# A change to a kernel

A Trainium2 kernel in Tile. Each change is traced through the code before it is run; then its result is given, and at the end why.

## The inputs

From the reference program:

~~~python
kernel_name = 'mk_seq_postln_d2_jaxref_r8_07a1cf'
~~~

The reference program's inputs, by name, type and shape:

~~~text
L0_attn_x: float32 [2, 1024, 128]
L0_attn_mask: bool [256, 256]
L0_attn_Wq: float32 [128, 128]
L0_attn_Wk: float32 [128, 128]
L0_attn_Wv: float32 [128, 128]
L0_attn_Wout: float32 [128, 128]
L0_ffn_wqkv: float32 [2, 128, 1536]
L0_ffn_q_scale: float32 [2, 64]
L0_ffn_k_scale: float32 [2, 64]
L0_ffn_wo: float32 [2, 512, 128]
L0_ffn_ln_g: float32 [2, 128]
L0_ffn_ln_b: float32 [2, 128]
L0_ffn_w1: float32 [2, 128, 682]
L0_ffn_b1: float32 [2, 682]
L0_ffn_w2: float32 [2, 341, 128]
L0_ffn_b2: float32 [2, 128]
L1_attn_Wq: float32 [2, 128, 128]
L1_attn_Wk: float32 [128, 128]
L1_attn_Wv: float32 [128, 128]
L1_attn_Wo: float32 [128, 256]
L1_ffn_gate_w: float32 [128, 8]
L1_ffn_fc_w: float32 [8, 128, 512]
L1_ffn_proj_w: float32 [8, 512, 128]
~~~

## The kernel

This version passes the check below. Parts that the changes do not touch are left out, as marked.

~~~python
from contextlib import ExitStack
import concourse.bass as bass
import concourse.tile as tile
from concourse import mybir
from concourse._compat import with_exitstack
F32 = mybir.dt.float32
AF = mybir.ActivationFunctionType
ALU = mybir.AluOpType
AX = mybir.AxisListType
P = 128
B = 2
T = 1024
D = 128
NBLK = 2
NT = 4
EPS = 1e-5
MASKED = -1.0e30
C_ID, C_SH, C_CARRY, C_BAND, C_BAND0, C_CAUSAL, C_REV, C_ONE = (
    0, 128, 256, 384, 512, 640, 768, 776,
)
C_TRI, C_ONES, C_REG, C_LE, C_CAP, C_J, C_DEST, C_DUMP = (
    777, 905, 1033, 1041, 1105, 1121, 1143, 1175,
)
E = 8
REGION = 32
ROWS = B * T
GROUPS = 4
SOON = 3
PARTS = (9, 8, 22)
TILES = sum(PARTS)
W = D + 16
C_ALL = C_DUMP + TILES
@with_exitstack
def transformer_kernel(ctx: ExitStack, tc: tile.TileContext, a, out):
    nc = tc.nc
    blocks = [(b, hf) for hf in range(NBLK) for b in range(B)]
    cp = ctx.enter_context(tc.tile_pool(name="const", bufs=1))
    xp = ctx.enter_context(tc.tile_pool(name="x", bufs=3))
    sp = ctx.enter_context(tc.tile_pool(name="small", bufs=3))
    cst = cp.tile([P, C_ALL], F32, name="cst")
    nc.sync.dma_start(cst[:, :C_BAND], a["cst"][:, :C_BAND])
    x = {}
    for b, hf in blocks:
        x[b, hf] = xp.tile([P, NT, D], F32, tag=f"x{b}{hf}", name=f"x0_{b}{hf}")
    for hf in range(NBLK):
# ... lines 46 to 48 left out
    wa = cp.tile([P, 4, D], F32, name="wa")
    for n, w in enumerate(("Wq", "Wk", "Wv", "Wout")):
        nc.scalar.dma_start(wa[:, n, :], a[w])
    for hf in range(NBLK):
# ... lines 53 to 64 left out
    neghalf = cp.tile([P, 1], F32, name="neghalf")
    nc.vector.memset(neghalf, -0.5)
    def transpose_tiles(ps, src, n):
        for i in range(n):
            nc.tensor.transpose(ps[:, i * P : (i + 1) * P], src(i), ident)
    def norm_tiles(n):
        return (
            sp.tile([P, n, 6], F32, tag="ln_st", name="ln_st"),
            sp.tile([P, n, 2], F32, tag="ln_mv", name="ln_mv"),
            sp.tile([P, n], F32, tag="ln_rs", name="ln_rs"),
        )
    def norm_stats(y, tiles, which):
        for i in which:
            nc.vector.bn_stats(tiles[0][:, i, :], y[:, i, :])
        for i in which:
            nc.vector.bn_aggr(tiles[1][:, i, :], tiles[0][:, i, :])
    def norm_power(tiles, n):
        _, mv, rs = tiles
        nc.gpsimd.tensor_scalar_add(rs, mv[:, :, 1], EPS)
        nc.gpsimd.tensor_tensor(rs, rs, neghalf.to_broadcast([P, n]), ALU.pow)
        return mv, rs
    def norm_factors(y, n):
        tiles = norm_tiles(n)
        norm_stats(y, tiles, range(n))
        return norm_power(tiles, n)
    def norm_apply(o, y, factors, which):
        mv, rs = factors
        for i in which:
            nc.vector.tensor_scalar(
                o[:, i, :], y[:, i, :], mv[:, i, 0:1], rs[:, i : i + 1], ALU.subtract, ALU.mult
            )
    AHEAD = 5
    def first_attention(pool, pool2, psm, loads, ws, tab):
        def ring(name):
            return psm.tile([P, 512], F32, tag="ring", bufs=8, name=name)
        UNITS, LATE = 16, 16 + AHEAD
        vps, kts = [], []
        for n in range(3):
            kt = pool.tile([P, T], F32, name=f"kTb{n}")
# ... lines 104 to 106 left out
        for n in range(4):
            qm = pool.tile([P, 512], F32, name=f"qm{n}")
            nc.vector.memset(qm, 0.0)
            qms.append(qm)
        for b in range(B):
            vp = pool.tile([P, 8, 16, 32], F32, name=f"vp{b}")
# ... lines 113 to 115 left out
        def heads(tile):
            return tile.rearrange("(h r) t -> h r t", r=32)
        def prepare_x(b, hf):
            if hf == 0:
                xTs[b] = pool2.tile([P, T], F32, tag="xT", name=f"xT{b}", bufs=1)
                zs[b] = pool2.tile([P, 8, D], F32, tag="z", name=f"z{b}", bufs=1)
                alls[b] = [
                    pool.tile([P, T], F32, tag=f"all{n}", name=f"all{n}{b}") for n in range(2)
                ]
            ps = ring("ps_xT")
            transpose_tiles(ps, lambda i: x[b, hf][:, i, :], 4)
            part = xTs[b][:, hf * 512 : (hf + 1) * 512]
            (nc.vector.tensor_copy if hf else nc.scalar.copy)(part, ps)
        def project(b, hf, n):
            ps = ring("ps_qk")
            part = slice(hf * 512, (hf + 1) * 512)
            nc.tensor.matmul(ps, wa[:, n, :], xTs[b][:, part], start=True, stop=True)
            if n == 0:
                nc.scalar.activation(alls[b][n][:, part], ps, AF.Copy, scale=8.0 ** -0.5)
            else:
                nc.vector.tensor_copy(alls[b][n][:, part], ps)
        def spread(u):
            b, g = divmod(u, 4)
            qa, qb = (qms[(2 * u + hf) % 4] for hf in range(2))
            for h in (1, 3, 0, 2):
                rows, to = slice(32 * g + 8 * h, 32 * g + 8 * h + 8), slice(32 * h, 32 * h + 8)
                nc.sync.dma_start(qa[to, :], alls[b][0][rows, :512])
                (nc.sync if u else nc.scalar).dma_start(kts[u % 3][to, :], alls[b][1][rows, :])
            for h in range(4):
                rows, to = slice(32 * g + 8 * h, 32 * g + 8 * h + 8), slice(32 * h, 32 * h + 8)
                nc.sync.dma_start(qb[to, :], alls[b][0][rows, 512:])
        def keep_q(m):
            qs[m] = pool2.tile([P, 512], F32, tag="q", name=f"q{m}", bufs=5)
            nc.gpsimd.tensor_copy(qs[m], qms[m % 4])
        def prepare_values(b, hf):
            ps = ring("ps_v")
            for i in range(4):
                t = hf * 4 + i
                nc.tensor.matmul(
                    ps[:, i * P : (i + 1) * P], xTs[b][:, t * P : (t + 1) * P], wa[:, 2, :],
                    start=True, stop=True,
                )
            nc.vector.tensor_copy(
                vps[b][:, hf * 4 : hf * 4 + 4, :, 0:8].rearrange("p t h d -> p (t h) d"),
                ps.rearrange("p (n d) -> p n d", d=8),
            )
        mxs, nms = {}, {}
        def max_score(m, h, j):
            q, k = qms[m % 4], kts[m // 2 % 3]
            if h == 0 and j == 0:
                mxs[m] = pool2.tile([P, 4, 4, 2], F32, tag="mx", name=f"mx{m}")
# ... lines 167 to 173 left out
            mx = mxs[m]
            return lambda: nc.vector.reduce_max(mx[:, head, qt, kh : kh + 1], s, axis=AX.X)
        def max_row(m):
            nm = pool2.tile([P, 16], F32, tag="nm", name=f"nm{m}")
            nc.vector.tensor_reduce(
                nm, mxs.pop(m).rearrange("p h t k -> p (h t) k"), AX.X, ALU.max, negate=True
            )
            nms[m] = nm
        def max_shift(m):
            ps = ring("ps_nm")
            nc.tensor.transpose(ps[:16, :P], nms.pop(m), ident)
            row = pool2.tile([16, P], F32, tag="row", name=f"row{m}")
            nc.scalar.copy(row, ps[:16, :P])
            nc.sync.dma_start(
                heads(qs[m])[:, 8:9, :].rearrange("h r (t c) -> h r t c", c=P), row
            )
        prs, avs = {}, {}
        def exp_score(m, h, j):
            q, k = qs[m], kts[m // 2 % 3]
            kt, head = h // 2, (h + 1) % 2 + 2 * j
            if h % 2 == 0 and j == 0:
                prs[m, kt] = pool2.tile([P, 4, 512], F32, tag="pr", name="pr", bufs=3)
            s = ring("s_exp")
            nc.tensor.matmul(
                s, k[32 * head : 32 * head + 32, kt * P : (kt + 1) * P],
                q[32 * head : 32 * head + 32, :], start=True, stop=True,
            )
            pr = prs[m, kt]
            return lambda: nc.scalar.activation(pr[:, head, :], s, AF.Exp)
        def values(m, kt, alone):
            g = m // 2 % 4
# ... lines 205 to 211 left out
            if kt == 0:
                avs[m] = pool2.tile([P, 512], F32, tag="av", name="av")
                (nc.vector.tensor_copy if alone else nc.scalar.copy)(avs[m], ps)
            elif alone:
                nc.vector.tensor_add(avs[m], avs[m], ps)
            else:
                part = pool2.tile([P, 512], F32, tag="avp", name="avp")
                nc.scalar.copy(part, ps)
                nc.gpsimd.tensor_add(avs[m], avs[m], part)
        def divide(m):
            b, g = divmod(m // 2, 4)
            qh = m % 2
            av = avs.pop(m)
            ps = ring("ps_av")
            transpose_tiles(ps, lambda i: av[:, i * P : (i + 1) * P], 4)
            psv = ps.rearrange("p (t h d) -> p t h d", t=4, h=4)
            rd = sp.tile([P, 4, 4], F32, tag="rd", name="rd")
# ... lines 229 to 237 left out
        def finish_z(b, hf):
            if hf == 0:
                zTs[b] = pool2.tile([P, T], F32, tag="xT", name=f"zT{b}", bufs=1)
            ps = ring("ps_zT")
            transpose_tiles(ps, lambda i: zs[b][:, hf * 4 + i, :], 4)
            nc.scalar.copy(zTs[b][:, hf * 512 : (hf + 1) * 512], ps)
        def finish_out(b, hf):
# ... lines 245 to 251 left out
            y = xp.tile([P, NT, D], F32, tag="y", bufs=2, name=f"y{b}{hf}")
# ... lines 253 to 256 left out
            xn = xp.tile([P, NT, D], F32, tag=f"x{b}{hf}", name=f"x1_{b}{hf}")
            finished[b, hf] = xn, y, norm_tiles(NT)
        def finish_stats(b, hf, which):
            xn, y, tiles = finished[b, hf]
            norm_stats(y, tiles, which)
            if which[-1] == NT - 1:
                finished[b, hf] = xn, y, norm_power(tiles, NT)
        def finish_norm(b, hf, which):
            xn, y, factors = finished[b, hf]
            norm_apply(xn, y, factors, which)
            x[b, hf] = xn
        also = {}
        def at(step, f, *args):
            also.setdefault(step, []).append((f, args))
        prepares = [(prepare_x, 0), (prepare_x, 1)]
        prepares += [(project, hf, n) for n, hf in ((1, 0), (1, 1), (0, 0), (0, 1))]
        for u in range(1, UNITS // 2):
            at(32 * u - 20, spread, u)
            for hf in range(2):
                at(32 * u - 4 + 2 * hf, keep_q, 2 * u + hf)
        for i, (f, *args) in enumerate(prepares):
            at(16 * 8 - 44 + 2 * i, f, 1, *args)
        for hf in range(2):
            at(16 * 8 + 4 + 2 * hf, prepare_values, 1, hf)
        for m in range(UNITS):
# ... lines 282 to 284 left out
            if m % 8 == 7:
# ... lines 286 to 289 left out
                pieces += [(finish_norm, hf, h) for hf in range(2) for h in halves]
                for i, (f, *args) in enumerate(pieces):
                    at(LATE + 16 * m + 23 + 4 * i, f, m // 8, *args)
        for i, load in enumerate(loads):
            at(24 + 2 * i, load)
        for t in range(8):
# ... lines 296 to 301 left out
        for hf in range(2):
            prepare_values(0, hf)
        LAG = 2
        due = [(LATE + 16 * m + 2 * kt + 1 + LAG, m, kt) for m in range(UNITS) for kt in range(8)]
        END, LAST = 16 * UNITS, LATE + 16 * UNITS
        t = 0
        while t < LAST or due or also:
            pairs = LATE - 1 > t or t > END
            scores = []
            for step in (t, t + 1) if pairs else (t,):
                m, h = divmod(step, 16)
                me, he = divmod(step - LATE, 16)
# ... lines 314 to 318 left out
            for consume in scores:
                consume()
            t += 2 if pairs else 1
            while due and due[0][0] < t:
                _, m, kt = due.pop(0)
# ... lines 324 to 328 left out
    HID = 341
    CH = [(0, 128), (128, 128), (256, 85)]
    def load_local(pool, layer, dma):
# ... lines 332 to 335 left out
        ):
            stays = layer == 1 and name not in ("wqkv", "wo", "sc")
            w[name] = (wl if stays else pool).tile(shape, F32, tag=f"{name}{layer}", name=f"{name}_{layer}")
        dma(w["wqkv"], a["wqkv"][layer])
        for n, s in enumerate(("q_scale", "k_scale")):
            row = a[s][layer : layer + 1, :]
            dma(w["sc"][:, 0, n, :], row.to_broadcast([P, 64]))
# ... lines 343 to 345 left out
        dma(w["w1"], a["w1"][layer])
        for c, (c0, m) in enumerate(CH):
            dma(w["w2"][:m, c, :], a["w2"][layer, c0 : c0 + m, :])
            for n in range(2):
# ... lines 350 to 357 left out
    def feed_forward(pool2, single, double, ws, x1s, lasts, mbufs=1, gbufs=2):
        ffs = {}
        def ff_shift(layer, b, hf):
# ... lines 361 to 368 left out
            else:
                lasts[layer, b] = xp.tile([P, 64], F32, tag="last", name="last", bufs=2)
                nc.gpsimd.tensor_copy(lasts[layer, b], x1[:, 3, 64:128])
            ffs[layer, b, hf] = {"sh": sh}
        def ff_stats(layer, b, hf):
            x1, sh = x1s[layer, b, hf], ffs[layer, b, hf]["sh"]
            h = pool2.tile([P, NT, D], F32, tag="h", name="h", bufs=2)
            nc.gpsimd.tensor_copy(h[:, :, 0:64], x1[:, :, 0:64])
            nc.vector.tensor_copy(h[:, :, 64:128], sh)
            tiles = norm_tiles(NT)
            norm_stats(h, tiles, range(NT))
            ffs[layer, b, hf] = {"h": h, "ln": tiles}
        def ff_power(layer, b, hf):
            f = ffs[layer, b, hf]
            f["ln"] = norm_power(f["ln"], NT)
        def ff_norm(layer, b, hf):
            f = ffs[layer, b, hf]
            norm_apply(f["h"], f["h"], f["ln"], range(NT))
        def ff_turn(layer, b, hf):
            f, w = ffs[layer, b, hf], ws[layer]
            ps = single("ps_hn")
            transpose_tiles(ps, lambda i: f["h"][:, i, :], NT)
            hnT = pool2.tile([P, 512], F32, tag="hnT", name="hnT", bufs=mbufs)
            nc.scalar.activation(hnT, ps, AF.Identity, scale=w["lng"], bias=w["lnb"])
            xb2 = pool2.tile([P, NT, D], F32, tag="xb2", name="xb2", bufs=2)
            nc.gpsimd.tensor_add(xb2, x1s[layer, b, hf], w["b2"].unsqueeze(1).to_broadcast([P, NT, D]))
            f["hnT"], f["xb2"], f["mts"] = hnT, xb2, []
        def ff_in(layer, b, hf, c):
# ... lines 397 to 404 left out
            gl = pool2.tile([P, 512], F32, tag="gl", name="gl", bufs=gbufs)
# ... lines 406 to 408 left out
        def ff_gate(layer, b, hf, c):
            f, w = ffs[layer, b, hf], ws[layer]
            m = CH[c][1]
            ps, gl = f["parts"].pop(c)
            mt = pool2.tile([P, 512], F32, tag=f"mt{c}", name=f"mt{c}", bufs=mbufs)
            nc.vector.scalar_tensor_tensor(
                mt[:m], ps[:m, :512], w["b1"][:m, 0, c : c + 1], gl[:m], ALU.add, ALU.mult
            )
            f["mts"].append(mt)
        def ff_out(layer, b, hf, which):
            f, w = ffs[layer, b, hf], ws[layer]
            ps = f["ps"] = single("ps_w2")
            for i in which:
                for c, (c0, m) in enumerate(CH):
                    nc.tensor.matmul(
                        ps[:, i * P : (i + 1) * P], f["mts"][c][:m, i * P : (i + 1) * P],
                        w["w2"][:m, c, :], start=(c == 0), stop=(c == 2),
                    )
        def ff_add(layer, b, hf, which):
            f = ffs[layer, b, hf]
            if which[0] == 0:
                f["x2"] = xp.tile([P, NT, D], F32, tag=f"x{b}{hf}", name=f"xf_{b}{hf}")
            part = slice(which[0], which[-1] + 1)
            nc.vector.tensor_add(
                f["x2"][:, part], f["ps"].rearrange("p (t d) -> p t d", d=D)[:, part], f["xb2"][:, part]
            )
            if which[-1] == NT - 1:
                x[b, hf] = ffs.pop((layer, b, hf))["x2"]
        return ff_shift, ff_stats, ff_power, ff_norm, ff_turn, ff_in, ff_gate, ff_out, ff_add
    def last_sum(x_in, b, hf):
        y = xp.tile([P, NT, D], F32, tag="y", bufs=2, name=f"yl{b}{hf}")
        nc.gpsimd.tensor_add(y, x[b, hf], x_in[b, hf])
        factors = norm_factors(y, NT)
        def normed():
            xn = xp.tile([P, NT, D], F32, tag=f"x{b}{hf}", name=f"x2_{b}{hf}")
            norm_apply(xn, y, factors, range(NT))
            x[b, hf] = xn
        return normed
    def scale_table(w, tab, t):
        nc.gpsimd.tensor_mul(tab[:, t], tab[:, t], w["sc"])
    def local_layers(pool, pool2, psl, ws, tab):
        def double(name):
            return psl.tile([P, 1024], F32, tag="d", bufs=3, name=name)
        def single(name):
            return psl.tile([P, 512], F32, tag="s", bufs=2, name=name)
        x_in = dict(x)
        tabls = [tab, pool.tile([P, 8, 2, 2, 64], F32, name="tab1")]
        nc.sync.dma_start(tabls[1], a["tab"].rearrange("(t p) a b d -> p t a b d", p=P))
        VB, VH = 6, 5
        vbufs, vhbufs = [], []
        for n in range(VB):
            v = pool.tile([P, 8, 65], F32, name=f"vb{n}")
            nc.gpsimd.memset(v[:, :, 64:65], 1.0)
            vbufs.append(v)
        for n in range(VH):
            vhbufs.append(pool.tile([P, 8, 65], F32, name=f"vh{n}"))
        N = 32
# ... lines 466 to 469 left out
        kcs = [pool.tile([P, 4, 64], F32, name=f"kc{b}") for b in range(B)]
        hTs, x1s, lasts, st = {}, {}, {}, [{} for _ in range(N)]
        def head(layer, b, hf):
            xb = x[b, hf]
            hT = pool2.tile([P, 513], F32, tag="hT", name="hT", bufs=3)
            ps = single("ps_hT")
            transpose_tiles(ps, lambda i: xb[:, i, :], NT)
            nc.scalar.copy(hT[0:64, 0:512], ps[0:64, :])
            nc.vector.tensor_copy(hT[64:128, 1:513], ps[64:128, :])
            if hf == 0:
                nc.gpsimd.memset(hT[64:128, 0:1], 0.0)
            else:
                nc.gpsimd.tensor_copy(hT[64:128, 0:1], hTs[layer, b, 0][64:128, 512:513])
            hTs[layer, b, hf] = hT
            x1s[layer, b, hf] = xp.tile([P, NT, D], F32, tag=f"x{b}{hf}", name=f"xl_{b}{hf}")
        ff_shift, ff_stats, ff_power, ff_norm, ff_turn, ff_in, ff_gate, ff_out, ff_add = feed_forward(
            pool2, single, double, ws, x1s, lasts
        )
        normed = {}
        def sum_up(b, hf):
            normed[b, hf] = last_sum(x_in, b, hf)
        def project(n):
            layer, b, t = tiles[n]
# ... lines 493 to 500 left out
            s["raw"] = pool2.tile([P, 1024], F32, tag="raw", name="raw", bufs=2)
            for k in (1, 0):
                nc.scalar.copy(s["raw"][:, k * 512 : (k + 1) * 512], ps[:, k * 512 : (k + 1) * 512])
        def rotate(n):
            layer, b, t = tiles[n]
            s = st[n]
            s["t1"] = pool2.tile([P, 2, 8, 64], F32, tag="t1", name="t1", bufs=3)
# ... lines 508 to 511 left out
            s["sq"] = pool2.tile([P, 1024], F32, tag="sq", name="sq", bufs=1)
            s["t2"] = pool2.tile([P, 2, 8, 64], F32, tag="t2", name="t2", bufs=2)
# ... lines 514 to 520 left out
        def squares(n):
            nc.scalar.activation(st[n]["sq"], st[n].pop("raw"), AF.Square)
        def project_v(n):
            layer, b, t = tiles[n]
            s = st[n]
            ps = single("ps_v2")
            nc.tensor.matmul(ps, s["hT"], ws[layer]["wqkv"][:, 1024:1536], start=True, stop=True)
            s["v"], s["vh"] = vbufs[n % VB], vhbufs[n % VH]
            s["v_ps"] = ps
        def keep_v(n):
            layer, b, t = tiles[n]
            s = st[n]
            nc.scalar.copy(s["v"][:, :, 0:64], s.pop("v_ps").rearrange("p (h d) -> p h d", d=64))
            if t:
                nc.sync.dma_start(s["vh"][0:64], st[n - 1 if t % NT else n - 5]["v"][64:128])
            else:
                nc.gpsimd.memset(s["vh"][0:64], 0.0)
            nc.sync.dma_start(s["vh"][64:128], s["v"][0:64])
        def factors(n):
            s = st[n]
            rn = s["rn"] = pool2.tile([P, 16], F32, tag="rn", name="rn", bufs=5)
            nc.vector.reduce_sum(rn, s.pop("sq").rearrange("p (h d) -> p h d", d=64), axis=AX.X)
            nc.vector.tensor_scalar_max(rn, rn, 1e-24)
            nc.gpsimd.tensor_tensor(rn, rn, neghalf.to_broadcast([P, 16]), ALU.pow)
        def rotate_sum(n):
            s = st[n]
            rot = s["rot"] = s["t1"].rearrange("p n h d -> p (n h d)")
            nc.vector.tensor_add(rot, rot, s.pop("t2").rearrange("p n h d -> p (n h d)"))
        def scale_k(n):
            s = st[n]
            k = s["t1"][:, 1]
            nc.gpsimd.tensor_mul(k, k, s["rn"][:, 8:16].unsqueeze(2).to_broadcast([P, 8, 64]))
        def transpose_qk(n):
            layer, b, t = tiles[n]
            s = st[n]
            ps = double("ps_rot")
            transpose_tiles(ps, lambda j: s["rot"][:, j * P : (j + 1) * P], 8)
            s["qT"] = pool2.tile([P, 4, P], F32, tag="qT2", name="qT2", bufs=1)
            kT = s["kT"]
            nc.scalar.copy(kT[:, :, 64:192], ps[:, 512:].rearrange("p (c k) -> p c k", c=4))
            nc.scalar.copy(s["qT"].rearrange("p c q -> p (c q)"), ps[:, :512])
        def keys_before(n):
            layer, b, t = tiles[n]
            kT = st[n]["kT"] = pool2.tile([P, 4, 192], F32, tag="kT2", name="kT2", bufs=4)
            if n and tiles[n - 1][2] == NT - 1:
                nc.gpsimd.tensor_copy(kcs[tiles[n - 1][1]], st[n - 1]["kT"][:, :, 128:192])
            if t == NT:
                nc.gpsimd.tensor_copy(kT[:, :, 0:64], kcs[b])
            elif t:
                nc.gpsimd.tensor_copy(kT[:, :, 0:64], st[n - 1]["kT"][:, :, 128:192])
            else:
                nc.gpsimd.memset(kT[:, :, 0:64], 0.0)
        def scores(n):
# ... lines 574 to 586 left out
            pm = s["pm"] = pool2.tile([P, 8, P], F32, tag="pm", name="pm", bufs=3)
            for r in range(2):
                nc.vector.tensor_add(
                    pm[:, 4 * r : 4 * r + 4, :], psv[:, r],
                    (band0 if t == 0 else band).unsqueeze(1).to_broadcast([P, 4, P]),
                )
            nb = s["nb"] = pool2.tile([P, 8], F32, tag="nb", name="nb", bufs=3)
# ... lines 594 to 598 left out
        def exps(n, ks):
            s = st[n]
            for k in ks:
                head = 2 * (k % 4) + k // 4
                nc.scalar.activation(
                    s["pm"][:, k, :], s["pm"][:, k, :], AF.Exp,
                    scale=s["rn"][:, head : head + 1], bias=s["nb"][:, k : k + 1],
                )
        def transpose_p(n):
            s = st[n]
            ps = double("ps_pT")
            transpose_tiles(ps, lambda k: s["pm"][:, k, :], 8)
            pT = s["pT"] = pool2.tile([P, 8, P], F32, tag="pT", name="pT", bufs=1)
            nc.scalar.copy(pT.rearrange("p n q -> p (n q)"), ps)
        def outputs(n):
            s = st[n]
            ps = s["po"] = double("ps_o")
            for r in range(2):
                for c in range(4):
                    for win in range(2):
                        nc.tensor.matmul(
                            ps[64 * win : 64 * win + 64, r * 512 + c * 65 : r * 512 + (c + 1) * 65],
                            s["pT"][:, 4 * r + c, 64 * win : 64 * win + 64],
                            s["v" if win else "vh"][:, 2 * c + r, :],
                            start=True, stop=True,
                        )
        def divide(n):
            s = st[n]
            po = s.pop("po").rearrange("p (r x) -> p r x", r=2)[:, :, :260].rearrange(
                "p r (c d) -> p r c d", d=65
            )
            rs = sp.tile([P, 2, 4], F32, tag="rs", name="rs", bufs=4)
            nc.vector.reciprocal(rs, po[:, :, :, 64])
            o = s["o"] = pool2.tile([P, 4, 2, 64], F32, tag="o", name="o", bufs=2)
            nc.vector.tensor_mul(
                o.rearrange("p c r d -> p r c d"), po[:, :, :, 0:64],
                rs.unsqueeze(3).to_broadcast([P, 2, 4, 64]),
            )
        def transpose_o(n):
            s = st[n]
            ps = single("ps_oT")
            transpose_tiles(ps, lambda c: s["o"][:, c].rearrange("p r d -> p (r d)"), 4)
            oT = s["oT"] = pool2.tile([P, 4, P], F32, tag="oT", name="oT", bufs=1)
            nc.scalar.copy(oT.rearrange("p c q -> p (c q)"), ps)
        def add_out(n):
            layer, b, t = tiles[n]
            s = st[n]
            ps = single("ps_wo")
            for c in range(4):
                nc.tensor.matmul(
                    ps[:, :D], s["oT"][:, c, :], ws[layer]["wo"][:, c, :], start=(c == 0), stop=(c == 3)
                )
            s["wo_ps"] = ps
        def add_x(n):
            layer, b, t = tiles[n]
            nc.vector.tensor_add(
                x1s[layer, b, t // NT][:, t % NT, :], st[n].pop("wo_ps")[:, :D],
                x_at[layer, b, t // NT][:, t % NT, :],
            )
        x_at = {(0, b, hf): x[b, hf] for b in range(B) for hf in range(NBLK)}
        early, turns, mid, post, gap, late = {}, {}, {}, {}, {}, {}
        def at(when, step, f, *args):
            when.setdefault(step, []).append((f, args))
        def do(when, step):
            for f, args in when.pop(step, ()):
                f(*args)
        def next_head(layer, b, hf):
            x_at[layer, b, hf] = x[b, hf]
            head(layer, b, hf)
        for k in range(7):
            block = layer, b, hf = k // 4, k % 2, k // 2 % 2
            ready = 4 * k + 9
            at(late, ready, ff_shift, *block)
            at(late, ready, ff_stats, *block)
            at(early, ready + 1, ff_power, *block)
            at(mid, ready + 1, ff_norm, *block)
            at(gap, ready + 1, ff_turn, *block)
            at(late, ready + 1, ff_in, *block, 0)
            at(early, ready + 2, ff_gate, *block, 0)
            at(turns, ready + 2, ff_in, *block, 1)
            at(mid, ready + 2, ff_gate, *block, 1)
            at(mid, ready + 2, ff_in, *block, 2)
            at(post, ready + 2, ff_gate, *block, 2)
            for n, half in enumerate(((0, 1), (2, 3))):
                at(turns, ready + 3 + n, ff_out, *block, half)
                at(mid, ready + 3 + n, ff_add, *block, half)
            if layer == 0:
                at(turns, ready + 5, next_head, 1, b, hf)
            else:
                at(late, ready + 4, sum_up, b, hf)
                if hf == 0:
                    at(early, ready + 5, lambda b, hf: normed[b, hf](), b, hf)
        for t in range(8):
            at(late, 4 + t, scale_table, ws[1], tabls[1], t)
        for k, (b, hf) in enumerate(blocks):
            if k:
                at(turns, 4 * k - 2, head, 0, b, hf)
            else:
                head(0, b, hf)
        def run(f, n, *args):
            if 0 <= n < N:
                f(n, *args)
        for step in range(N + 6):
# ... lines 702 to 705 left out
            run(add_x, step - 6)
            do(early, step)
            run(transpose_qk, step - 2)
            run(transpose_p, step - 4)
            do(turns, step)
            run(project, step)
            run(rotate, step)
            do(mid, step)
            run(scores, step - 2)
            do(post, step)
            run(exps, step - 3, range(4))
            run(transpose_o, step - 5)
            run(exps, step - 3, range(4, 8))
            run(outputs, step - 4)
            run(divide, step - 4)
            do(gap, step)
            run(squares, step)
            run(project_v, step)
            run(keep_v, step)
            run(add_out, step - 5)
            do(late, step)
        assert not early and not turns and not mid and not post and not gap and not late
        return normed[0, 1], x_in, x1s, lasts
    def second_attention(pool, pool2, poolf, single, double, route, wc, woc, cs, ws, left):
        N = 16
        tiles = [(b, t) for t in range(8) for b in range(B)]
        kTs = {b: pool.tile([P, T], F32, name=f"kTc{b}") for b in range(B)}
        vs = {b: pool.tile([P, 8, D], F32, name=f"vc{b}") for b in range(B)}
        xTs, ys, st = {}, {}, [{} for _ in range(N)]
        def head(b, hf):
            ps = single("ps_xTc")
            transpose_tiles(ps, lambda i: x[b, hf][:, i, :], NT)
            xTs[b, hf] = pool2.tile([P, 512], F32, tag="xTc", name="xTc", bufs=4)
            nc.scalar.copy(xTs[b, hf], ps)
            ys[b, hf] = pool2.tile([P, NT, D], F32, tag="yc", name=f"yc{b}{hf}", bufs=4)
        def project(n):
            b, t = tiles[n]
            hf, i = divmod(t, NT)
            ps = st[n]["ps"] = single("ps_qkv")
            nc.tensor.matmul(
                ps, xTs[b, hf][:, i * P : (i + 1) * P], wc, start=True, stop=True
            )
        def rotate(n):
# ... lines 749 to 752 left out
            t1 = pool2.tile([P, 3, 2, 64], F32, tag="t1c", name="t1c", bufs=2)
            t2 = pool2.tile([P, 3, 2, 64], F32, tag="t2c", name="t2c", bufs=2)
            for k, o in enumerate((t1, t2)):
                nc.vector.tensor_mul(
                    o.rearrange("p n s d -> p (n s) d"), q4,
# ... lines 758 to 760 left out
            rot = s["rot"] = pool2.tile([P, 3, 2, 64], F32, tag="rotc", name="rotc", bufs=2)
            nc.gpsimd.tensor_sub(rot[:, :, 0, :], t1[:, :, 0, :], t2[:, :, 1, :])
            nc.gpsimd.tensor_add(rot[:, :, 1, :], t1[:, :, 1, :], t2[:, :, 0, :])
        def transpose_qk(n):
            b, t = tiles[n]
            s = st[n]
            ps = single("ps_rotc")
            transpose_tiles(ps, lambda k: s["rot"][:, k].rearrange("p s d -> p (s d)"), 3)
            s["qT"] = pool2.tile([P, 2, P], F32, tag="qTc", name="qTc", bufs=3)
            nc.scalar.activation(
                s["qT"].rearrange("p n q -> p (n q)"), ps[:, :256], AF.Copy, scale=float(D) ** -0.5
            )
            nc.scalar.copy(kTs[b][:, t * P : (t + 1) * P], ps[:, 256:384])
# ... lines 774 to 786 left out
        def exps(n):
# ... lines 788 to 790 left out
            s["pc"] = pool2.tile([P, 2, T], F32, tag="pc", name="pc", bufs=2)
            s["sums"] = pool2.tile([P, 2], F32, tag="sumc", name="sumc", bufs=6)
            nmx = pool2.tile([P, 2], F32, tag="nmxc", name="nmxc", bufs=2)
            for k, ps in enumerate(s.pop("sc")):
                nc.vector.tensor_add(ps[:, n_k - P : n_k], ps[:, n_k - P : n_k], causal)
                nc.vector.tensor_reduce(nmx[:, k : k + 1], ps[:, :n_k], AX.X, ALU.max, negate=True)
# ... lines 797 to 800 left out
        def transpose_p(n):
            b, t = tiles[n]
            s = st[n]
            s["pT"] = pool2.tile([P, 8, 2, P], F32, tag="pTc", name="pTc", bufs=2)
            for k0 in range(0, t + 1, 2):
                k1 = min(k0 + 2, t + 1)
                ps = single("ps_pTc")
                transpose_tiles(
                    ps,
                    lambda j: s["pc"][:, j % 2, (k0 + j // 2) * P : (k0 + j // 2 + 1) * P],
                    2 * (k1 - k0),
                )
# ... lines 813 to 815 left out
        def outputs(n):
            b, t = tiles[n]
            s = st[n]
            ot = single("ps_oc")
            for kt in range(t + 1):
                nc.tensor.matmul(
                    ot[:, :256], vs[b][:, kt, :], s["pT"][:, kt].rearrange("p n q -> p (n q)"),
                    start=(kt == 0), stop=(kt == t),
                )
            s["oT"] = pool2.tile([P, 2, P], F32, tag="oTc", name="oTc", bufs=3)
            nc.scalar.copy(s["oT"].rearrange("p n q -> p (n q)"), ot[:, :256])
# ... lines 827 to 843 left out
        def run(f, n, *args):
            if 0 <= n < N:
                f(n, *args)
        def pair(f, p, *args):
            if 0 <= p < N // 2:
                f(p, *args)
        def group(f, g, *args):
            if 0 <= g < SOON:
                f(g, *args)
        norm_before, x_in, x1s, lasts = left
        ff_shift, ff_stats, ff_power, ff_norm, ff_turn, ff_in, ff_gate, ff_out, ff_add = feed_forward(
            poolf, single, double, ws, x1s, lasts, mbufs=2, gbufs=4
        )
        early, late, normed = {}, {}, {}
        def at(when, step, f, *args):
            when.setdefault(step, []).append((f, args))
        def do(when, step):
            for f, args in when.pop(step, ()):
                f(*args)
        def sum_up(b):
            normed[b] = last_sum(x_in, b, 1)
        block = (1, 1, 1)
        at(late, 0, ff_shift, *block)
        at(late, 0, ff_stats, *block)
        at(early, 1, norm_before)
        at(late, 0, ff_power, *block)
        at(early, 1, ff_norm, *block)
        at(late, 1, ff_turn, *block)
        at(late, 1, head, 0, 1)
        for c, step in enumerate((2, 2, 3)):
            at(late, step, ff_in, *block, c)
            at(early, step + 1, ff_gate, *block, c)
        at(late, 4, ff_out, *block, range(NT))
        at(early, 5, ff_add, *block, range(NT))
        at(late, 5, sum_up, 1)
        at(early, 6, lambda: normed[1]())
        at(late, 6, head, 1, 1)
        at(late, 1, route.lay_out)
        for b in range(B):
            head(b, 0)
        def one(step, run_experts):
# ... lines 885 to 889 left out
            run(transpose_qk, step - 1)
            do(early, step)
            if odd:
                pair(route.norm, p)
# ... lines 894 to 917 left out
            if not odd:
                pair(lambda p: route.stats(p, [ys[b, p // NT][:, p % NT, :] for b in range(B)]), p)
            if step == N + 2:
                route.table(1)
# ... lines 922 to 925 left out
            if odd and p % 2 and not end:
                group(route.choose, p // 2)
            do(late, step)
        def rest(run_experts):
            for step in range(FF_STEPS, N + 5):
                one(step, run_experts)
        FF_STEPS = 8
        for step in range(FF_STEPS):
            one(step, None)
        assert not early and not late
        return rest
    class Route:
        def __init__(self, pool, pool2, single, gate, xs):
            self.pool, self.pool2, self.single, self.gate, self.xs = pool, pool2, single, gate, xs
            self.base = pool.tile([P, E], F32, name="base")
            nc.vector.tensor_copy(self.base, cst[:, C_REG : C_REG + E])
            self.tabs = {}
            self.used = pool.tile([P, E + 1], F32, name="used")
# ... lines 944 to 947 left out
            self.oh = [pool.tile([P, 5, E], F32, name=f"oh{n}") for n in range(2)]
            for oh in self.oh:
                nc.gpsimd.memset(oh[:, 4, :], 0.0)
        def lay_out(self):
            for g in range(GROUPS):
                xe = self.st[g]["xe"] = self.pool.tile([P, 4, 2, W], F32, name=f"xe{g}")
                for k in range(2):
                    nc.gpsimd.memset(xe[:, :, k, D + 2 :], 1.0 - k)
                nc.gpsimd.tensor_copy(
                    xe[:, :, :, D + 1].rearrange("p n k -> p k n"),
                    cst[:, C_DEST : C_DEST + 32].rearrange("p (k n) -> p k n", k=2)[:, :, 4 * g : 4 * g + 4],
                )
        def stats(self, p, ys):
            s = self.pairs[p]
            s["ys"] = ys
            st6 = sp.tile([P, B, 6], F32, tag="r_st", name="r_st")
            mv = s["mv"] = sp.tile([P, B, 2], F32, tag="r_mv", name="r_mv")
            rs = s["rs"] = sp.tile([P, B], F32, tag="r_rs", name="r_rs")
            for b in range(B):
                nc.vector.bn_stats(st6[:, b, :], ys[b])
            for b in range(B):
                nc.vector.bn_aggr(mv[:, b, :], st6[:, b, :])
            nc.gpsimd.tensor_scalar_add(rs, mv[:, :, 1], EPS)
            nc.gpsimd.tensor_tensor(rs, rs, neghalf.to_broadcast([P, B]), ALU.pow)
        def norm(self, p):
            s = self.pairs[p]
            g, h = divmod(p, 2)
            s["xe"] = self.st[g]["xe"][:, 2 * h : 2 * h + 2]
            for b in range(B):
                nc.vector.tensor_scalar(
                    s["xe"][:, b, 0, :D], s["ys"][b], s["mv"][:, b, 0:1], s["rs"][:, b : b + 1],
                    ALU.subtract, ALU.mult,
                )
            nc.gpsimd.tensor_copy(s["xe"][:, :, 1, :D], s["xe"][:, :, 0, :D])
        def turn(self, p):
            s = self.pairs[p]
            ps = self.single("ps_xr")
            for b in range(B):
                nc.tensor.transpose(ps[:, b * P : (b + 1) * P], s["xe"][:, b, 0, :D], ident)
            s["xT"] = self.pool2.tile([P, B * P], F32, tag="xTr", name="xTr", bufs=2)
            nc.scalar.copy(s["xT"], ps[:, : B * P])
        def logits(self, p):
# ... lines 990 to 997 left out
            if h == 0:
                self.st[g]["lg"] = self.pool2.tile([P, 4, E], F32, tag="g_lg", name="g_lg", bufs=2)
# ... lines 1000 to 1002 left out
        def choose(self, g):
            s = self.st[g]
            rev = revidx.unsqueeze(1).to_broadcast([P, 4, E])
            def wide(v):
                return v.unsqueeze(2).to_broadcast([P, 4, E])
            rest = self.pool2.tile([P, 4, E], F32, tag="g_rest", name="g_rest", bufs=2)
            at = self.pool2.tile([P, 2, 4], F32, tag="g_at", name="g_at", bufs=2)
            ms = s["ms"] = self.pool2.tile([P, 2, 4], F32, tag="g_ms", name="g_ms", bufs=2)
            ohs = s["ohs"] = self.pool2.tile([P, 2, 4, E], F32, tag="g_ohs", name="g_ohs", bufs=2)
# ... lines 1012 to 1023 left out
            ex = s["ex"] = self.pool2.tile([P, 2, 4], F32, tag="g_ex", name="g_ex", bufs=2)
            nc.vector.tensor_sub(ex, ms, ms[:, 0:1].to_broadcast([P, 2, 4]))
        def ranks(self, g):
            s = self.st[g]
            nc.scalar.activation(s["ex"], s["ex"], AF.Exp)
            ps = self.single("ps_rank")
            oh = self.oh[g % 2].rearrange("p n e -> p (n e)")
            ones = cst[:, C_ONES : C_ONES + P]
            nc.tensor.matmul(ps[:, :40], cst[:, C_TRI : C_TRI + P], oh, start=True, stop=False)
            for n in range(1, 5):
                nc.tensor.matmul(
                    ps[:, 8 * n : 40], ones, oh[:, : 40 - 8 * n], start=False, stop=(n == 4)
                )
            s["rank"], s["count"] = ps[:, :32], ps[:, 32:40]
        def place(self, g):
            s = self.st[g]
            rk = self.pool2.tile([P, 4, E], F32, tag="g_rk", name="g_rk", bufs=2)
# ... lines 1041 to 1045 left out
            rows = self.pool2.tile([P, 2, 4, E], F32, tag="g_rows", name="g_rows", bufs=2)
            nc.vector.tensor_mul(rows, s["ohs"], rk.unsqueeze(1).to_broadcast([P, 2, 4, E]))
            row = s["row"] = self.pool2.tile([P, 2, 4], F32, tag="g_row", name="g_row", bufs=2)
            nc.vector.reduce_sum(row, rows, axis=AX.X)
            idx = s["idx"] = self.pool2.tile([P, 2, 4], mybir.dt.int32, tag="g_idx", name="g_idx", bufs=4)
            sm = self.pool2.tile([P, 4], F32, tag="g_sm", name="g_sm", bufs=2)
# ... lines 1052 to 1057 left out
        def scatter(self, g, n):
            s = self.st[g]
            for _ in range(1):
                for k in range(2):
# ... lines 1062 to 1066 left out
                    ))
                    for part in range(g - 1):
                        tc.declare_no_dep(i, group=f"part {part}", reason="other rows")
                    tc.add_to_no_dep_group(f"put {g}", i)
        def const(self, c, *n):
            v = cst[:, c : c + n[0] * (n[1] if len(n) > 1 else 1)]
            return v.rearrange("p (a b) -> p a b", a=n[0]) if len(n) > 1 else v
        def tile(self, shape, name):
            return self.pool.tile(shape, F32, name=name)
        def tiles_above(self, name, more):
            v = nc.vector
            n = self.tile([P, E], f"{name}_n")
            v.scalar_tensor_tensor(n, self.base, -float(more), self.const(C_REG, E), ALU.add, ALU.subtract)
            over = self.tile([P, E, 16], f"{name}_over")
            v.tensor_tensor(
                over, n.unsqueeze(2).to_broadcast([P, E, 16]),
                self.const(C_CAP, 16).unsqueeze(1).to_broadcast([P, E, 16]), ALU.is_gt,
            )
            v.reduce_sum(n, over, axis=AX.X)
            return n
        def ends(self, name, n):
            v = nc.vector
            upto = self.tile([P, E, E], f"{name}_upto")
            v.tensor_mul(upto, self.const(C_LE, E, E), n.unsqueeze(1).to_broadcast([P, E, E]))
            end = self.tile([P, E], f"{name}_end")
            v.reduce_sum(end, upto, axis=AX.X)
            return end
        def listed(self, name, number, end, step, start):
            v = nc.vector
            past = self.tile([P, number, E], f"{name}_past")
# ... lines 1097 to 1101 left out
            to = self.tile([P, number], f"{name}_to")
            v.reduce_sum(to, past, axis=AX.X)
            v.scalar_tensor_tensor(to, to, start, self.const(C_J, number), ALU.add, ALU.add)
            tab = self.pool.tile([P, number], mybir.dt.int32, name=f"{name}_tab")
            v.tensor_scalar(tab, to, float(E * REGION - 1), 0.0, ALU.min, ALU.add)
            return tab
        def table(self, part):
            v = nc.vector
            last = part == len(PARTS) - 1
            name, number = f"t{part}", PARTS[part]
            used = self.used[:, :E]
            n = self.tiles_above(name, 0 if last else P - 1)
            v.tensor_sub(n, n, used)
            end = self.ends(name, n)
            step = self.tile([P, E], f"{name}_step")
            v.tensor_sub(step, self.used[:, 1:], used)
            v.scalar_tensor_tensor(step, step, float(REGION), n, ALU.add, ALU.subtract)
            self.tabs[part] = self.listed(name, number, end, step, self.used[:, 0:1])
            if not last:
                v.tensor_sub(end, n, end)
# ... lines 1122 to 1124 left out
    def apart(group, inst):
        i = inst.ins
        tc.declare_no_dep(i, group=group, reason="disjoint rows")
        tc.add_to_no_dep_group(group, i)
        return i
    def experts(pool2, pool3, single, double, route, ew, xs, yr):
# ... lines 1131 to 1133 left out
        BUFS = 8
        def load(j):
            s = st[j]
            s["x"] = pool2.tile([P, W], F32, tag="xj", name="xj", bufs=BUFS)
            s["w"] = pool2.tile([P, 1024], F32, tag="wj", name="wj", bufs=BUFS)
            part = 0 if j < PARTS[0] else 1 if j < PARTS[0] + PARTS[1] else 2
            n = j - sum(PARTS[:part])
            tab = route.tabs[part][0:1, n : n + 1]
            at = nc.values_load(
                tab, engines=[mybir.EngineType.SP], min_val=0, max_val=E * REGION - 1,
# ... lines 1144 to 1148 left out
            i = nc.sync.dma_start(s["x"], xst[bass.ds(at, 1)].rearrange("o p c -> (o p) c")).ins
            for g in range(part + 2, GROUPS):
                tc.declare_no_dep(i, group=f"put {g}", reason="full without it")
            tc.add_to_no_dep_group(f"part {part}", i)
        def turn(j):
            s = st[j]
            ps = single("ps_xj")
            nc.tensor.transpose(ps[:, :P], s["x"][:, :D], ident)
            s["xT"] = pool2.tile([P, P], F32, tag="xTj", name="xTj", bufs=4)
            nc.vector.tensor_copy(s["xT"], ps[:, :P])
            no = s["no"] = sp.tile([P, 1], F32, tag="no", name="no", bufs=6)
# ... lines 1160 to 1164 left out
            s["own"] = pool2.tile([P, D], F32, tag="own", name="own", bufs=4)
            nc.scalar.activation(s["own"], s["x"][:, :D], AF.Identity, scale=s["x"][:, D + 2 : D + 3])
        def up(j):
            s = st[j]
            ps = double("ps_fc")
            for f in range(4):
                nc.tensor.matmul(
                    ps[:, f * P : (f + 1) * P], s["w"][:, f * P : (f + 1) * P], s["xT"],
                    start=True, stop=True,
                )
            s["g"] = pool2.tile([P, 512], F32, tag="gj", name="gj", bufs=3)
            nc.scalar.activation(s["g"], ps[:, :512], AF.Gelu)
        def down(j):
# ... lines 1178 to 1184 left out
            y = pool2.tile([P, D], F32, tag="yj", name="yj", bufs=6)
# ... lines 1186 to 1188 left out
            to = sp.tile([P, 1], mybir.dt.int32, tag="to", name="to", bufs=6)
# ... lines 1190 to 1193 left out
        def begin(n):
            for j in range(n, n + BUFS):
                load(j)
        def run_all(n):
            if n == 0:
                begin(n)
            elif n == 1:
                turn(0)
                turn(1)
            else:
                for k in range(TILES + 1):
                    for f, j in ((up, k), (turn, k + 2), (down, k - 1), (load, k - 1 + BUFS)):
# ... lines 1206 to 1228 left out
        def finish():
            parts = {}
            for b in range(B):
                both = pool3.tile([P, 2, T], F32, tag="pc", name="part", bufs=2)
# ... lines 1233 to 1240 left out
            def end(b, hf):
                y = parts[b, hf, 0]
                mv, rs = facts[b, hf]
                shift = sp.tile([P, NT], F32, tag="shift", name="shift")
                nc.vector.scalar_tensor_tensor(shift, mv[:, :, 0], -1.0, rs, ALU.mult, ALU.mult)
                for i in range(NT):
                    nc.scalar.activation(
                        y[:, i, :], y[:, i, :], AF.Identity, bias=shift[:, i : i + 1], scale=rs[:, i : i + 1]
                    )
                nc.sync.dma_start(
                    out[b, hf * 512 : (hf + 1) * 512].rearrange("(t p) d -> p t d", p=P), y
                )
# ... lines 1253 to 1261 left out
    wl = ctx.enter_context(tc.tile_pool(name="wl", bufs=1))
    loads = []
    def later(*args):
        loads.append(lambda: nc.sync.dma_start(*args))
    wlocal = tc.tile_pool(name="wlocal", bufs=1)
    wlp = wlocal.__enter__()
    ws = [load_local(wlp, 0, later)]
    tab = wlp.tile([P, 8, 2, 2, 64], F32, name="tab")
    later(tab, a["tab"].rearrange("(t p) a b d -> p t a b d", p=P))
    wc = wl.tile([P, 512], F32, name="wc")
    later(wc, a["wc"])
    cs = wl.tile([P, 8, 2, 64], F32, name="cs")
    later(cs, a["cs"].rearrange("(t p) s d -> p t s d", p=P))
    woc = wl.tile([P, 2, D], F32, name="woc")
    later(woc, a["woc"].rearrange("(n p) d -> p n d", p=P))
    gate = wl.tile([P, 8], F32, name="gate")
    later(gate, a["gate_w"])
    ws.append(load_local(wlp, 1, later))
    dr = ctx.enter_context(tc.tile_pool(name="dr", bufs=1, space=bass.MemoryType.DRAM))
    xs = dr.tile([E * REGION * P, W], F32, name="xs")
    yr = dr.tile([1 + 2 * ROWS + TILES * P, D], F32, name="yr")
    ew = dr.tile([E * P, 1024], F32, name="ew")
    def later_too(*args):
        loads.append(lambda: nc.scalar.dma_start(*args))
    zero = cp.tile([P, W], F32, name="zero")
# ... lines 1287 to 1297 left out
    with (
        tc.tile_pool(name="a1", bufs=1) as p1, tc.tile_pool(name="a2", bufs=2) as p2,
        tc.tile_pool(name="psm", bufs=1, space=bass.MemoryType.PSUM) as psm,
# ... lines 1301 to 1303 left out
    with (
        tc.tile_pool(name="l1", bufs=1) as p1, tc.tile_pool(name="l2", bufs=1) as p2,
        tc.tile_pool(name="psl", bufs=1, space=bass.MemoryType.PSUM) as psl,
# ... lines 1307 to 1310 left out
    with (
        tc.tile_pool(name="c1", bufs=1) as p1, tc.tile_pool(name="c2", bufs=1) as p2,
        tc.tile_pool(name="psc", bufs=1, space=bass.MemoryType.PSUM) as psc,
        tc.manual_schedule(engines=ordered | {mybir.EngineType.Pool, mybir.EngineType.SP}),
    ):
        def double(name):
            return psc.tile([P, 1024], F32, tag="d", bufs=2, name=name)
        def single(name):
            return psc.tile([P, 512], F32, tag="s", bufs=4, name=name)
        route = Route(p1, p2, single, gate, xs)
        with tc.tile_pool(name="cf", bufs=1) as pf:
            rest = second_attention(p1, p2, pf, single, double, route, wc, woc, cs, ws, left)
        with tc.tile_pool(name="ce", bufs=1) as pe:
# ... lines 1324 to 1355 left out
    half = np.arange(0, 64, 2, dtype=f)
# ... lines 1357 to 1369 left out
_PLAIN = {
# ... lines 1371 to 1376 left out
def kernel(**inputs):
# ... lines 1378 to 1380 left out
    data = {k: np.asarray(inputs[name]) for k, name in _PLAIN.items()}
# ... lines 1382 to 1391 left out
    for k, v in data.items():
        v = np.ascontiguousarray(v)
        arrays[f"in_{k}"] = v
        aps[k] = nc.dram_tensor(f"in_{k}", v.shape, mybir.dt.from_np(v.dtype), kind="ExternalInput").ap()
    out = nc.dram_tensor("out", (B, T, D), F32, kind="ExternalOutput").ap()
# ... lines 1397 to 1401 left out
~~~

## The check

Each version is built for the chip and then run in the instruction-level simulator with its race detector on. The run must end, and the outputs must be finite and agree with the reference within bounds. A version can fail by a data race, a semaphore race, a deadlock, NaN or inf, wrong values, a read of memory that it has not written, or a refusal by the build. The simulator fills memory that was never written with NaN and refuses most reads of bytes that still belong to an earlier tile. Tile gives a tile its slot at its first write; tiles of one tag take their slots in the order in which the code first writes them, while other ready work may be reordered; a deadlock over slots is found when the kernel is built.

## Change 1, to the kernel above

~~~diff
--- before.py
+++ after.py
@@ -671,23 +671,24 @@
             at(late, ready, ff_shift, *block)
             at(late, ready, ff_stats, *block)
             at(early, ready + 1, ff_power, *block)
-            at(mid, ready + 1, ff_norm, *block)
-            at(gap, ready + 1, ff_turn, *block)
-            at(late, ready + 1, ff_in, *block, 0)
-            at(early, ready + 2, ff_gate, *block, 0)
-            at(turns, ready + 2, ff_in, *block, 1)
-            at(mid, ready + 2, ff_gate, *block, 1)
-            at(mid, ready + 2, ff_in, *block, 2)
-            at(post, ready + 2, ff_gate, *block, 2)
-            for n, half in enumerate(((0, 1), (2, 3))):
-                at(turns, ready + 3 + n, ff_out, *block, half)
-                at(mid, ready + 3 + n, ff_add, *block, half)
+            at(gap, ready + 1, ff_norm, *block)
+            at(late, ready + 1, ff_turn, *block)
+            at(late, ready + 2, ff_in, *block, 0)
+            at(early, ready + 3, ff_gate, *block, 0)
+            at(turns, ready + 3, ff_in, *block, 1)
+            at(mid, ready + 3, ff_gate, *block, 1)
+            at(mid, ready + 3, ff_in, *block, 2)
+            at(post, ready + 3, ff_gate, *block, 2)
+            for n, part in enumerate(((0, 1), (2, 3)) if k < 6 else (range(NT),)):
+                step = ready + 4 + n
+                at(turns, step, ff_out, *block, part)
+                at(mid, step, ff_add, *block, part)
             if layer == 0:
-                at(turns, ready + 5, next_head, 1, b, hf)
+                at(turns, ready + 6, next_head, 1, b, hf)
             else:
-                at(late, ready + 4, sum_up, b, hf)
+                at(late, step, sum_up, b, hf)
                 if hf == 0:
-                    at(early, ready + 5, lambda b, hf: normed[b, hf](), b, hf)
+                    at(early, step + 1, lambda b, hf: normed[b, hf](), b, hf)
         for t in range(8):
             at(late, 4 + t, scale_table, ws[1], tabls[1], t)
         for k, (b, hf) in enumerate(blocks):
~~~

### Trace

1. Hunk by hunk.
- `ff_norm` goes from `mid` to `gap` of step ready+1. It touches `h`, `ln_mv` and `ln_rs`.
- `ff_turn` goes from `gap` to `late` of ready+1. It touches PSUM tag `s`, `hnT` and `xb2`.
- The three `ff_in`/`ff_gate` pairs go one step later. They touch their PSUM parts, `gl` and `mt0..2`.
- `ff_out`/`ff_add` go one step later, and for k=6 they become one call with `range(NT)`. They touch tag `s` and tag `x{b}{hf}`.
- `next_head` goes from ready+5 to ready+6. It touches `hT` (bufs=3), tag `s` and `x_at`.
- `sum_up` goes to `late` of the last `step`, and its `normed` call to step+1. They touch `y` (bufs=2) and the `ln_*` tags.

2. Do all entries still run? With N=32 the loop covers steps 0..37.
- k=0, ready=9: norm and turn at 10, first `ff_in` at 11, gates at 12, `ff_out` at 13 and 14, `next_head` at 15.
- k=3, ready=21: `ff_out` at 25 and 26, `next_head` at 27.
- k=4, ready=25: `ff_out` at 29 and 30, `sum_up` late 30, `normed` early 31.
- k=5, ready=29: `ff_out` at 33 and 34, `sum_up` late 34, `normed` early 35.
- k=6, ready=33: turn late 34, `ff_in` 0 late 35, gates at 36, `ff_out` and `ff_add` at 37, `sum_up` late 37. Since hf=1 there is no `normed` entry.
With two halves k=6 would have needed step 38; the `if k < 6 else (range(NT),)` avoids it. The closing `assert not early ...` holds, and `return normed[0, 1]` finds the key.

3. Is the single-call form complete? `ff_out` with `range(NT)` writes columns 0..511 of one `ps_w2`, each 128-column piece with c=0 start and c=2 stop. The groups follow each other in disjoint columns. A later start clears the bits of finished groups only, and per the Trainium skill's PSUM page it clears bits and not data. In `ff_add`, `which[0] == 0` creates `x2`, `part` is 0..4, and `which[-1] == NT - 1` publishes `x[b, hf]`. The read covers exactly what was written.

4. Is `x[b, hf]` ready for `next_head`? For k=0 the second `ff_add` is in `mid` of 14, and `next_head` is in `turns` of 15. The head writes `hT` there. The first layer-1 `project` is tile 16 at step 16. For k=3: `ff_add` 26, head 27, tile 28 at step 28. The spare is one step, and `do(turns, step)` comes before `run(project, step)` in any case. `x_at[1,b,hf]` is first read by `add_x` at step 22 for tile 16. The body of `project` is partly left out, but it is called only from its own step.

5. Does the `hT` ring of 3 hold? Head order stays 0..7. Head 4 (step 15) needs a third slot while heads 2 and 3 may be live. Head 1 was last needed by tiles 4..7 and by head 3 at step 10. Head 6 (step 23) reads column 512 of head 4 (step 15), with head 5 between them. That is three live at most, so it closes.

6. Who else is in flight in the one-buffer tags? Block k+1 has ready'=ready+4.
- `hnT` (bufs=1): block k's last reader is `ff_in` 2 at ready+3. The next writer is `ff_turn` at ready+5 late.
- `mt0..2` (bufs=1): last read by `ff_out` at ready+5 turns. Next written at ready+7.
- `xb2` (bufs=2): read by `ff_add` at ready+5 mid. The next write is at ready+5 late, and a second slot exists.
- `gl` (bufs=2): each gate follows its `ff_in` before the next allocation.
- `h` (bufs=2): written at ready, last read by the turn at ready+1.
No writer waits on a reader placed behind it.

7. Can the PSUM tag `s` (bufs=2) lock up now that the turn comes after `add_out`? In step ready+1, from `transpose_o` on and for k<6, the order is `ps_oT`, `ps_v2`, `ps_wo`, then `ps_hn`. `ps_wo` stays live until `add_x` in the next step, so one slot must serve `ps_hn`. That is the slot of `ps_v2`, which `keep_v` reads with `nc.scalar.copy` ahead of `add_out`. `ps_hn` is read at once by the activation into `hnT`. The next single tile comes in step ready+2, after `add_x` has been placed. Before that `add_x`, DVE has the work of the previous step and the left-out lines 702 to 705. The printed chain contains no third live single.

8. Do two single users now meet in `turns`? For block 0: `ff_in` 12, `ff_out` 13 and 14, head 15. Block 1 uses 16, 17, 18 and 19. Layer-0 heads sit at 2, 6 and 10. `ff_out` is consumed in `mid` with only `project` (tag `d`) and `rotate` (no PSUM tile) between them. The slots suffice.

9. Tag `d` (bufs=3): the body of `ff_in` is partly left out. Its call positions within a step are the old ones moved by one step, with first part `late`, gate `early`, then `turns`/`mid`/`mid`/`post`. The surrounding attention calls repeat every step, so the interleaving on `d` in a full step is the same. At steps 35..37 some attention calls have run out, so there is less pressure.

10. Is the norm input ready? `ff_power` runs in `early` of ready+1 on GpSimd. `ff_norm` follows in `gap` and `ff_turn` in `late`, so the transposes read the normalised `h`. The dependencies go through tile accesses that Tile orders.

11. The `ln_*` ring (bufs=3): stats of k=5 at 29, sum of k=4 at late 30 (used at 31), stats of k=6 at 33 (used at gap 34), sum of k=5 at late 34 (used at 35), sum of k=6 at late 37 (held to early 1 of the next phase). At late 0 there, `ff_stats` of (1,1,1) takes another. At most two are live. The `y` tag holds k=6 from 37 to early 1, and the next `y` comes at late 5.

12. Tag `x{b}{hf}` (bufs=3) with the long-lived `x_in`: at `ff_add` of layer 0 the live tiles are `x_in` and `xf`. Layer 1's `xl` is first written at 4k+22, long after the layer-0 `xl` was last read by `xb2` at 4k+10. Layer 1's `xf` for k=4 comes at 29, when `xf` of layer 0 was last read by `add_x` at 25. `normed` writes its tile after the sum that frees two tiles. There is no cycle.

13. Hand-over: `second_attention` calls `head(b, 0)` first, which needs `x[0,0]` (early 31) and `x[1,0]` (early 35). `norm_before` in early 1 sets `x[0,1]` before `head` at late 1. Names hold: `step` and `part` are evaluated when `at` is called, and the lambda takes `b, hf` as arguments.

14. Weighing: no fault was found. The riskiest new access is `ps_hn` allocated behind a live `ps_wo`, closed by `keep_v` having freed the other slot. The tightest timing is k=6 ending in step 37, closed by the single `range(NT)` call. The left-out parts of `ff_in` and lines 702 to 705 leave a small doubt. The forecast is that the version passes.

Verdict before the run: it passes the check (chance of passing: 90 in 100).

### Result

The version passed the check. It also gave the right result on a Trainium2 chip.

## Why change 1 passed

A near version read memory that it had not written, or went out of bounds:

~~~text
RuntimeError: Attempt to read data for psum tensor ps_w2_9303 (id: 1521) accessed memory that's potentially conflicting with
  - ps_sh_9102 (line 453, id: 1504)
  - ps_wo_9290 (line 453, id: 1519)
~~~

From that version to this one:

~~~diff
--- before.py
+++ after.py
@@ -680,8 +680,8 @@
             at(mid, ready + 3, ff_in, *block, 2)
             at(post, ready + 3, ff_gate, *block, 2)
-            for n, half in enumerate(((0, 1), (2, 3))):
-                step = ready + 4 + (n if k < 6 else 0)
-                at(turns, step, ff_out, *block, half)
-                at(mid, step, ff_add, *block, half)
+            for n, part in enumerate(((0, 1), (2, 3)) if k < 6 else (range(NT),)):
+                step = ready + 4 + n
+                at(turns, step, ff_out, *block, part)
+                at(mid, step, ff_add, *block, part)
             if layer == 0:
                 at(turns, ready + 6, next_head, 1, b, hf)
~~~

The place that could break is `f["ps"]`. Each call of `ff_out` runs `ps = f["ps"] = single("ps_w2")`, so a second call takes a new PSUM tile and replaces the name. `ff_add` then reads columns `part` of whatever `f["ps"]` holds.

In the near version `(n if k < 6 else 0)` put both halves of k=6 (ready 33) at step 37. `do(turns, step)` ran both `ff_out` calls before `do(mid, step)` ran either `ff_add`. The second tile received only columns 256..511, and the first `ff_add` read its columns 0..255. The message fits: the read of `ps_w2_9303` met bytes of the earlier tiles `ps_sh_9102` and `ps_wo_9290`. That the block is k=6 is likely, since the message gives no block, but the two versions differ only there.

In this version k=6 has one part, `range(NT)`: one tile, columns 0..511 written, then one `ff_add` over all of them. For k<6 the halves stay in separate steps (13 and 14 for k=0), each `ff_add` following its own `ff_out` before the next rebinding. One call is also what fits, as a second step would be 38 and `range(N + 6)` ends at 37.

The deciding rule comes from the code (the rebinding) and the message (the refused read).

The trace in hindsight. The forecast was right. Step 3 decided it: one `ps_w2`, all four 128-column pieces written, and "The read covers exactly what was written." Step 2 rightly added that a second step would be 38, past the last step 37. Neither step said that `f["ps"]` is rebound by each `ff_out`, nor checked that for k<6 each half is added before the next call; step 14 ranked `ps_hn` behind `ps_wo` as the riskiest access instead. Steps 4, 8 and 9 leaned on left-out parts of `project` and `ff_in`, and step 7 on the left-out lines at the start of the step loop. The simulator pass settles those doubts for the check, and the separate chip run gave the right result.

To carry over. When two calls scheduled in separate steps are moved into one step, check whether each call rebinds a shared entry such as `f["ps"]` to a new tile before the first consumer runs, and whether every column read was written in the tile then bound.
